# Rebalancing of the opening normalise/transpose stage between ScalarE and VectorE, with retimed weight-difference, prefetch and residual steps

A Trainium2 kernel in raw Bass for eight cores, reviewed for correctness before it was run.

## The reference

~~~python
import numpy as np
import jax
import jax.numpy as jnp
def _softmax(x, axis=-1):
    return jax.nn.softmax(x, axis=axis)
def _gelu(x):
    return jax.nn.gelu(x, approximate=True)
def _silu(x):
    return jax.nn.silu(x)
def _sigmoid(x):
    return jax.nn.sigmoid(x)
def _layernorm(x, axis=-1, eps=1e-5):
    m = jnp.mean(x, axis=axis, keepdims=True)
    v = jnp.var(x, axis=axis, keepdims=True)
    return (x - m) / jnp.sqrt(v + eps)
def _scatter_add(tgt, idx, src, axis=0):
    return tgt.at[idx].add(src)
def _segment_sum(src, seg, n):
    return jax.ops.segment_sum(src, seg, n)
kernel_name = 'mk_recurrent_d1_jaxref_1024_9f5075'
def setup_inputs(seed: int = 0):
    np.random.seed(seed)
    _w = jnp.asarray
    def _L0_attn_setup():
        import jax, jax.numpy as jnp
        import numpy as np
        DECAY_MIN = 0.9
        DECAY_MAX = 0.999
        def _reference_tuple_inner(x, Wq, Wk, Wv, Wo, bo, Wg, bg, decay_param):
            B, L, D = x.shape
            M = Wq.shape[1]
            decay = DECAY_MIN + jax.nn.sigmoid(decay_param) * (DECAY_MAX - DECAY_MIN)
            q = x @ Wq
            k = x @ Wk
            v = x @ Wv
            gates = jax.nn.sigmoid(x @ Wg + bg)[..., 0]
            S0 = jnp.zeros((B, M, M), x.dtype)
            def scan_fn(S, inp):
                q_t, k_t, v_t, g_t = inp
                gk = k_t * g_t[:, None]
                gv = v_t * g_t[:, None]
                S = decay * S + gk[:, :, None] * gv[:, None, :]
                out_t = jnp.einsum('bd,bde->be', q_t, S)
                return (S, out_t)
            S_final, outs = jax.lax.scan(scan_fn, S0, (q.transpose(1, 0, 2), k.transpose(1, 0, 2), v.transpose(1, 0, 2), gates.T))
            outs = outs.transpose(1, 0, 2)
            y = outs @ Wo + bo
            return (y, S_final)
        key = jax.random.key(seed)
        ks = jax.random.split(key, 6)
        B, L, D, M = (8, 4096, 1024, 64)
        s = 0.02
        return {'x': jax.random.normal(ks[0], (B, L, D), jnp.float32), 'Wq': jax.random.normal(ks[1], (D, M), jnp.float32) * s, 'Wk': jax.random.normal(ks[2], (D, M), jnp.float32) * s, 'Wv': jax.random.normal(ks[3], (D, M), jnp.float32) * s, 'Wo': jax.random.normal(ks[4], (M, D), jnp.float32) * s, 'bo': jnp.zeros((D,), jnp.float32), 'Wg': jax.random.normal(ks[5], (D, 1), jnp.float32) * s, 'bg': jnp.zeros((1,), jnp.float32), 'decay_param': jnp.full((1,), 0.5, jnp.float32)}
    _L0_attn_in = _L0_attn_setup()
    def _L0_ffn_setup():
        import jax, jax.numpy as jnp
        import numpy as np
        DIM = 1024
        HIDDEN = 3072
        SCALE = 1.0 / 127.0
        def _dequant(w_int, dtype):
            return w_int.astype(dtype) * jnp.asarray(SCALE, dtype)
        key = jax.random.key(seed)
        k_x, k_g, k_u, k_d = jax.random.split(key, 4)
        x = jax.random.normal(k_x, (4, 2048, DIM), dtype=jnp.float32)
        w_gate = jax.random.randint(k_g, (HIDDEN, DIM), -127, 128, dtype=jnp.int32)
        w_up = jax.random.randint(k_u, (HIDDEN, DIM), -127, 128, dtype=jnp.int32)
        w_down = jax.random.randint(k_d, (DIM, HIDDEN), -127, 128, dtype=jnp.int32)
        return {'x': x, 'w_gate': w_gate, 'w_up': w_up, 'w_down': w_down}
    _L0_ffn_in = _L0_ffn_setup()
    _d = {
        "L0_attn_x": _L0_attn_in["x"],
        "L0_attn_Wq": _L0_attn_in["Wq"],
        "L0_attn_Wk": _L0_attn_in["Wk"],
        "L0_attn_Wv": _L0_attn_in["Wv"],
        "L0_attn_Wo": _L0_attn_in["Wo"],
        "L0_attn_bo": _L0_attn_in["bo"],
        "L0_attn_Wg": _L0_attn_in["Wg"],
        "L0_attn_bg": _L0_attn_in["bg"],
        "L0_attn_decay_param": _L0_attn_in["decay_param"],
        "L0_ffn_w_gate": _L0_ffn_in["w_gate"],
        "L0_ffn_w_up": _L0_ffn_in["w_up"],
        "L0_ffn_w_down": _L0_ffn_in["w_down"],
    }
    _x0 = _d["L0_attn_x"]
    _d["L0_attn_x"] = jax.random.normal(jax.random.fold_in(jax.random.key(seed), 1), (4, 4096, 1024), dtype=_x0.dtype)
    del _x0
    return _d
def reference(L0_attn_x, L0_attn_Wq, L0_attn_Wk, L0_attn_Wv, L0_attn_Wo, L0_attn_bo, L0_attn_Wg, L0_attn_bg, L0_attn_decay_param, L0_ffn_w_gate, L0_ffn_w_up, L0_ffn_w_down):
    def _L0_attn_ref(x, Wq, Wk, Wv, Wo, bo, Wg, bg, decay_param):
        import jax, jax.numpy as jnp
        import numpy as np
        DECAY_MIN = 0.9
        DECAY_MAX = 0.999
        def _reference_tuple_inner(x, Wq, Wk, Wv, Wo, bo, Wg, bg, decay_param):
            B, L, D = x.shape
            M = Wq.shape[1]
            decay = DECAY_MIN + jax.nn.sigmoid(decay_param) * (DECAY_MAX - DECAY_MIN)
            q = x @ Wq
            k = x @ Wk
            v = x @ Wv
            gates = jax.nn.sigmoid(x @ Wg + bg)[..., 0]
            S0 = jnp.zeros((B, M, M), x.dtype)
            def scan_fn(S, inp):
                q_t, k_t, v_t, g_t = inp
                gk = k_t * g_t[:, None]
                gv = v_t * g_t[:, None]
                S = decay * S + gk[:, :, None] * gv[:, None, :]
                out_t = jnp.einsum('bd,bde->be', q_t, S)
                return (S, out_t)
            S_final, outs = jax.lax.scan(scan_fn, S0, (q.transpose(1, 0, 2), k.transpose(1, 0, 2), v.transpose(1, 0, 2), gates.T))
            outs = outs.transpose(1, 0, 2)
            y = outs @ Wo + bo
            return (y, S_final)
        return _reference_tuple_inner(x, Wq, Wk, Wv, Wo, bo, Wg, bg, decay_param)[0]
    def _L0_ffn_ref(x, w_gate, w_up, w_down):
        import jax, jax.numpy as jnp
        import numpy as np
        DIM = 1024
        HIDDEN = 3072
        SCALE = 1.0 / 127.0
        def _dequant(w_int, dtype):
            return w_int.astype(dtype) * jnp.asarray(SCALE, dtype)
        wg = _dequant(w_gate, x.dtype)
        wu = _dequant(w_up, x.dtype)
        wd = _dequant(w_down, x.dtype)
        gate = jnp.einsum('bsd,hd->bsh', x, wg)
        up = jnp.einsum('bsd,hd->bsh', x, wu)
        h = jax.nn.silu(gate) * up
        return jnp.einsum('bsh,dh->bsd', h, wd)
    x = L0_attn_x
    xn = _layernorm(x, axis=-1)
    s = _L0_attn_ref(xn, L0_attn_Wq, L0_attn_Wk, L0_attn_Wv, L0_attn_Wo, L0_attn_bo, L0_attn_Wg, L0_attn_bg, L0_attn_decay_param)
    g = _silu(_L0_ffn_ref(xn, L0_ffn_w_gate, L0_ffn_w_up, L0_ffn_w_down))
    x = x + s * g
    return x
~~~

## The kernel before

This version passed the check below.

Parts that the change does not touch are left out, as marked.

~~~python
import numpy as np
import ml_dtypes
from contextlib import ExitStack
import concourse.bass as bass
import concourse.mybir as mybir
from concourse.bass_utils import run_bass_kernel_spmd
F32 = mybir.dt.float32
F16 = mybir.dt.float16
BF16 = mybir.dt.bfloat16
I32 = mybir.dt.int32
AF = mybir.ActivationFunctionType
OP = mybir.AluOpType
D = 1024
M = 64
H = 3072
N = 2048
NH = N // 2
NCH = N // 128
HCH = NCH // 2
NDC = D // 128
NHC = H // 128
WC = 194
NXS = 4
NGU = 5
NPAIR = NHC // 2
NCST = 64 + 192 + 4 + NCH + 2
QS = float(np.float32(1.0 / 127.0))
HS = 2.0 ** -7
EPS = 1e-5
DECAY_MIN, DECAY_MAX = 0.9, 0.999
SIDE = ("tr", "cw", "kvg", "qkT", "px", "S0", "score", "recur")
PLAIN = [(0, 0), (1, 0), (0, 1), (1, 1)]
DSEQ = [(0, 1), (0, 5), (0, 2), (0, 6), (1, 1), (0, 7), (0, 3), (0, 4), (1, 5), (1, 6), (1, 2), (1, 7), (1, 3), (1, 4)]
DSEQ += [(P, m) for P in range(2, 8) for m in (1, 5, 6, 2, 7, 3, 4)]
def down_stage(half, hooks, norms):
    out = []
    for k, (P, m) in enumerate(DSEQ[28 * half:28 * half + 28]):
        p = P % 4
        sums = lambda *which: [("SD", (P + 1, i)) for i in which] if p < 3 else []
        tail = lambda n: [("dres", (P, n)), ("dst", (P, n))]
        out.append(("dp", (P, m)))
        out += norms.get(k, [])
        behind = []
        if m == 1:
            out.append(("dB", P))
        elif m == 5:
            out.append(("dm5", P))
        elif m == 6:
            out.append(("addD", P))
            if p == 0:
                out += [("SD", (P, 4))] + [("TD", (half, 4, n)) for n in range(3)]
            else:
                out += sums(1, 2)
        elif m == 2:
            out += [("wo", (P, 0)), ("dsilu", (P, 0)), ("dfin", (P, 0))]
            if P != 4:
                behind = tail(0)
        elif m == 7:
            out += [("wo", (P, 1)), ("addM", P)]
            if p == 0:
                out += sums(1, 2)
            out += [("dsilu", (P, 1)), ("dfin", (P, 1))]
            behind = (tail(0) if P == 4 else []) + tail(1)
        elif m == 3:
            out += [("wo", (P, 2)), ("dsilu", (P, 2)), ("dfin", (P, 2))] + sums(3) + tail(2)
        else:
            out += [("tcopy_act", 0)] if P == 0 else []
            out += [("tcopy", 2)] if P == 2 else []
            out += [("dsilu", (P, 3)), ("dfin", (P, 3))] + sums(4) + tail(3)
            if P < 7:
                behind += [("res_load", 2 * P + 2), ("res_load", 2 * P + 3)]
            if P == 1:
                behind += [("tcopy", 1)]
        out += hooks.get(k, []) + behind
    return out
def stage_order():
    order = [("x_load", i) for i in range(8)]
    order += [("decay_0", 0), ("warm", 13), ("gate_load", 0), ("stats", 0), ("norm", 0), ("up_load", 0), ("tr", 0),
              ("warm", 6), ("stats", 1), ("norm", 1), ("tr", 1), ("warm", 3),
              ("stats", 2), ("norm", 2), ("wa_load", 0), ("ev", 0), ("tr", 2), ("warm", 8), ("ev", 1),
              ("stats", 3), ("norm", 3), ("gate_load", 1), ("tr", 3), ("warm", 4),
              ("ev", 2), ("stats", 4), ("norm", 4), ("up_load", 1), ("ev", 3), ("decay_1", 0), ("gate_load", 2)]
    order += [("gate", 0), ("plain", 0), ("up", 0), ("stats", 5), ("norm", 5), ("up_load", 2), ("tr", 4),
              ("stats", 6), ("norm", 6), ("gate_load", 3), ("tr", 5), ("kvg", 0), ("h", 0), ("ev", 4), ("kvg_ev", 0),
              ("kvg", 1), ("kvg", 2), ("tr", 6), ("stats", 7), ("norm", 7), ("up_load", 3), ("ev", 5),
              ("kvg_ev", 1), ("gate", 1), ("plain", 1), ("ev", 6), ("kvg_ev", 2), ("kvg", 3), ("tr", 7),
              ("ev", 7), ("kvg_ev", 3), ("up", 1), ("gate_load", 4), ("up_load", 4), ("px_load", 0)]
    order += [("gate", 2), ("plain", 2), ("up", 2), ("h", 1), ("TS_0", 1), ("h", 2), ("kvg", 4), ("kvg_ev", 4),
              ("px_load", 1)]
    order += [("gate", 3), ("plain", 3), ("up", 3), ("h", 3), ("TS_1", 1), ("kvg", 5), ("kvg_ev", 5),
              ("wd_load", 0), ("wd_load", 1), ("decay_2", 0)]
    slots = [[] for _ in range(4 * NPAIR)]
    slots[4] = [("kvg", 6), ("kvg_ev", 6), ("cw", 0)]
    slots[5] = [("kvg", 7), ("kvg_ev", 7)]
    slots[8] = [("gates_0", 0)]
    slots[10] = [("gates_1", 0)]
    slots[12] = [("kvs_v", 0)]
    slots[16] = [("kvs_k", 0)]
    slots[18] = [("zeros", 0)]
    for i in range(16):
        slots[max(4, 3 + 2 * i)].append(("px_sq", i))
        slots[5 + 2 * i].append(("px", i))
        if i % 2 == 1 and i // 2 + 2 < 8:
            slots[5 + 2 * i].append(("px_load", i // 2 + 2))
    for c in range(HCH):
        slots[10 + 2 * c].append(("qkT", c))
    slots[36] += [("px_gates_0", 0)]
    slots[37] += [("px_gates_1", 0)]
    slots[40] += [("px_gates_2", 0)]
    slots[41] += [("px_scale", 0)]
    slots[42] += [("px_scale", 1)]
    slots[43] += [("S0", 0)]
    slots[44] += [("res_load", 0), ("res_load", 1)]
    for n, pos in enumerate((34, 34, 35, 35, 39, 44)):
        slots[pos].append(("TD", (0, 1, n)))
    slots[45].append(("SD_early", (0, 1)))
    slots[46].append(("SD_early", (0, 2)))
    for k in range(5):
        slots[43 + k] += [("score", k), ("mask", k)]
        if k > 0:
            slots[43 + k].append(("recur", k - 1))
    for pos in range(4, 4 * NPAIR):
        order.append(("win", pos))
        order += slots[pos]
        order += [("wd_load", n) for n in range(2, 12) if 8 + (n - 2) * 7 // 3 == pos]
        order += [("wd_load", n) for n in range(12, NHC) if 30 + (n - 12) * 5 // 4 == pos]
    order += [("x_load", 8 + i) for i in range(NXS)]
    order += [("SD_late", (0, 1)), ("SD_late", (0, 2))] + [("TD", (0, 2, n)) for n in range(3)]
    order += [("SD", (0, 3))] + [("TD", (0, 3, n)) for n in range(3)]
    hooks = {0: [("recur", 4)], 1: [("score", 5), ("mask", 5)], 3: [("recur", 5)], 4: [("score", 6), ("mask", 6)],
             6: [("recur", 6), ("score", 7), ("mask", 7)], 8: [("recur", 7)]}
    hook = lambda k: hooks.setdefault(k, [])
    at = (7, 8, 9, 11, 12, 13, 15, 16)
    norms = {at[j] + 2: [("norm", 8 + j)] for j in range(1, 8)}
    for j in range(8):
        hook(at[j]).append(("stats", 8 + j))
    hook(8).append(("norm", 8))
    for j in range(8):
        if j < 4:
            hook(at[j] + 2).append(("x_load", 12 + j))
        hook(at[j] + 3).extend([("tr", 8 + j), ("ev", 8 + j)])
        hook(18 + j).extend([("kvg", 8 + j), ("kvg_ev", 8 + j)])
    hook(22).extend([("gu_pre", 24), ("gu_pre", 25)])
    hook(24).extend([("gu_pre", 26), ("gu_pre", 27), ("gu_pre", 28)])
    for i in range(4):
        hook(21 + i).append(("T_half", i))
    hook(26).extend([("S_half", 0), ("qkT", 8)])
    hook(27).extend([("S_half", 1), ("qkT", 9)])
    order += down_stage(0, hooks, norms)
    slots = [[] for _ in range(4 * NPAIR)]
    for c in range(2, HCH):
        slots[c].append(("qkT", 8 + c))
    slots[2].append(("gates_0", 1))
    slots[4].append(("gates_1", 1))
    slots[6].append(("kvs_v", 1))
    slots[7].append(("kvs_k", 1))
    for k in range(HCH):
        slots[12 + 3 * k] += [("score", 8 + k), ("mask", 8 + k)]
        slots[14 + 3 * k] += [("recur", 8 + k)]
    slots[40].append(("SD_early", (4, 1)))
    slots[44] += [("SD_early", (4, 2)), ("TD", (1, 2, 0))]
    slots[45].append(("TD", (1, 2, 1)))
    slots[46].append(("TD", (1, 2, 2)))
    for pos in range(4 * NPAIR):
        order += [("win", 4 * NPAIR + pos)] + slots[pos]
    order += [("SD_late", (4, 1)), ("SD_late", (4, 2))] + [("TD", (1, 2, n)) for n in range(3, 6)]
    order += [("SD", (4, 3))] + [("TD", (1, 3, n)) for n in range(3)]
    order += down_stage(1, {}, {})
    return order
def build_nc():
    nc = bass.Bass("TRN2", target_bir_lowering=False)
    xpfm = nc.dram_tensor("xpfm", [8, 128, NDC * 256], F32, kind="ExternalInput").ap()
    xtm = nc.dram_tensor("xtm", [N, D], F32, kind="ExternalInput").ap()
    wall = nc.dram_tensor("wall", [128, NDC * WC], F32, kind="ExternalInput").ap()
    wob = nc.dram_tensor("wob", [M + 1, D], F32, kind="ExternalInput").ap()
    wgu = nc.dram_tensor("wgu", [NHC, 128, 2048], I32, kind="ExternalInput").ap()
    wdt = nc.dram_tensor("wdt", [NHC, 128, 1024], I32, kind="ExternalInput").ap()
    cst = nc.dram_tensor("cst", [128, NCST], F32, kind="ExternalInput").ap()
    out = nc.dram_tensor("out", [N, D], F32, kind="ExternalOutput").ap()
    order = stage_order()
    with ExitStack() as stack:
        E_ = stack.enter_context
        sb = lambda name, shape, dt: E_(nc.sbuf_tensor(name, shape, dt))
        xnT = sb("xnT", [128, NDC * NH], F16)
        wd = sb("wd", [128, NHC * 1024], F16)
        hT = sb("hT", [128, NHC * NH], F16)
        gu = [sb(f"gu{i}", [128, 2048], F16) for i in range(NGU)]
        xs = [sb(f"xs{i}", [128, D], F32) for i in range(NXS)]
        xnt_all = sb("xnt_all", [128, 2 * D], F16)
        xpsq_all = sb("xpsq_all", [128, 2 * D], BF16)
        S_w = [sb(f"S_w{i}", [128, 1024], F16) for i in range(4)]
        m5 = [sb(f"m5_{i}", [128, 512], F32) for i in range(2)]
        wa = sb("wa", [128, NDC * WC], BF16)
        wo = sb("wo", [M + 1, D], BF16)
        qkv = sb("qkv", [128, HCH * 192], BF16)
        kvs = sb("kvs", [128, HCH * 128 + 64], BF16)
        kvp = sb("kvp", [128, NCH * 128], BF16)
        qkT = sb("qkT", [128, HCH * 256], BF16)
        outsa = sb("outsa", [M + 1, NH], BF16)
        pt = [sb(f"pt{i}", [128, 128], BF16) for i in range(2)]
        S_bf = [sb(f"S_bf{i}", [128, 128], BF16) for i in range(2)]
        sg_all = sb("sg_all", [128, 3 * 512], F32)
        xr = [sb(f"xr{i}", [128, D], F32) for i in range(2)]
        con = sb("con", [128, NCST], F32)
        pw = sb("pw", [128, 4 + NCH], F32)
        cwn = sb("cwn", [128, 129], F32)
        bst = [sb(f"bst{i}", [128, 12], F32) for i in range(2)]
        mv = sb("mv", [128, 2 * NCH], F32)
        ve = sb("ve", [128, NCH], F32)
        rs = sb("rs", [128, NCH], F32)
        nb = sb("nb", [128, NCH], F32)
        su = sb("su", [128, 2 * NCH], F32)
        zo = sb("zo", [128, NCH], F32)
        zp = sb("zp", [128, NCH], F32)
        t16 = [sb(f"t16_{i}", [128, NCH], F32) for i in range(6)]
        g8 = sb("g8", [128, NCH], F32)
        gw8 = sb("gw8", [128, NCH], F32)
        gd8 = sb("gd8", [128, NCH], F32)
        e8 = [sb(f"e8_{i}", [128, HCH], F32) for i in range(3)]
        econst = sb("econst", [128, 1], F32)
        mhalf = sb("mhalf", [128, 1], F32)
        dtmp = [sb(f"dtmp{i}", [128, 1], F32) for i in range(3)]
        dcy = sb("dcy", [128, 1], F32)
        tscr = sb("tscr", [128, 1], F32)
        xnt = [xnt_all[:, D * i:D * i + D] for i in range(2)]
        xpsq = [xpsq_all[:, D * i:D * i + D] for i in range(2)]
        SD_home = [xpsq_all[:].bitcast(F16), kvp[:].bitcast(F16)]
        T_w = [t[:].bitcast(F16) for t in xs]
        xp = [t[:].bitcast(BF16) for t in xr]
        sg = [sg_all[:, 512 * i:512 * i + 512] for i in range(3)]
        id16 = con[:, 0:64].bitcast(F16)
        idb, tril, mean_w = (con[:, 64 * i:64 * i + 64].bitcast(BF16) for i in range(1, 4))
        kbf = con[:, 64:256].bitcast(BF16)
        pexp = con[:, 256:260 + NCH]
        decb, bgb = con[:, 260 + NCH:261 + NCH], con[:, 261 + NCH:262 + NCH]
        bank = [E_(nc.psum_tensor(f"bank{i}", [128, 512], F32)) for i in range(8)]
        W_A, W_B, W_D = bank[4:6], bank[0:2], bank[2:4]
        sem = lambda name: E_(nc.semaphore(name))
        ld_const = sem("ld_const")
        ld_wa = sem("ld_wa")
        ld_wo = sem("ld_wo")
        ld_x = [sem(f"ld_x{i}") for i in range(8)]
        ld_xp = [sem(f"ld_xp{i}") for i in range(2)]
        ld_gate = [sem(f"ld_gate{i}") for i in range(NGU)]
        ld_up = [sem(f"ld_up{i}") for i in range(NGU)]
        ld_wd = [sem(f"ld_wd{i}") for i in range(2)]
        ld_tc = [sem(f"ld_tc{i}") for i in range(3)]
        ld_res = [sem(f"ld_res{i}") for i in range(2)]
        st_out = [sem(f"st_out{i}") for i in range(2)]
        pe_cw = sem("pe_cw")
        pe_tr = sem("pe_tr")
        pe_kvg = sem("pe_kvg")
        pe_qkT = sem("pe_qkT")
        pe_px = sem("pe_px")
        pe_S0 = sem("pe_S0")
        pe_score = sem("pe_score")
        pe_recur = sem("pe_recur")
        pe_gate = sem("pe_gate")
        pe_up = sem("pe_up")
        pe_m1 = sem("pe_m1")
        pe_m2 = sem("pe_m2")
        pe_m3 = sem("pe_m3")
        pe_m4 = sem("pe_m4")
        pe_m5 = sem("pe_m5")
        pe_m6 = sem("pe_m6")
        pe_m7 = sem("pe_m7")
        pe_wo = sem("pe_wo")
        pe_dprod = sem("pe_dprod")
        act_norm = sem("act_norm")
        act_xnT = sem("act_xnT")
        act_qkT = sem("act_qkT")
        act_pxsq = sem("act_pxsq")
        act_silu = sem("act_silu")
        act_seed = sem("act_seed")
        act_final = sem("act_final")
        act_dseed = sem("act_dseed")
        dve_const = sem("dve_const")
        dve_dcy = sem("dve_dcy")
        dve_cw = sem("dve_cw")
        dve_bst = sem("dve_bst")
        dve_mv = sem("dve_mv")
        dve_ve = sem("dve_ve")
        dve_xnT = sem("dve_xnT")
        dve_kvg = sem("dve_kvg")
        dve_zn = sem("dve_zn")
        dve_gate = sem("dve_gate")
        dve_kvs = sem("dve_kvs")
        dve_su = sem("dve_su")
        dve_px = sem("dve_px")
        dve_pstep = sem("dve_pstep")
        dve_pve = sem("dve_pve")
        dve_pzn = sem("dve_pzn")
        dve_kvp = sem("dve_kvp")
        dve_S0 = sem("dve_S0")
        dve_mask = sem("dve_mask")
        dve_state = sem("dve_state")
        dve_T = sem("dve_T")
        dve_S = sem("dve_S")
        dve_add = sem("dve_add")
        dve_h = sem("dve_h")
        dve_sg = sem("dve_sg")
        dve_res = sem("dve_res")
        dve_TD = sem("dve_TD")
        dve_SD = sem("dve_SD")
        dve_dadd = sem("dve_dadd")
        pool_dec = sem("pool_dec")
        pool_pw = sem("pool_pw")
        pool_rs = sem("pool_rs")
        pool_nb = sem("pool_nb")
        pool_e = sem("pool_e")
        pool_prs = sem("pool_prs")
        pool_pe = sem("pool_pe")
        pool_res = sem("pool_res")
        pool_zero = sem("pool_zero")
        def x_tile(i):
            if 4 <= i < 8:
                return wd[:, (i + 4) * 2048:(i + 5) * 2048].bitcast(F32)
            return xs[i % NXS][:]
        def x_landed(i):
            return (ld_x[i], 16) if i < 8 else (ld_x[i % NXS], 16 * (i // NXS))
        def xnT_by_act(i):
            return i in (1, 6) or i >= 8
        def xnT_done(i):
            if xnT_by_act(i):
                return act_xnT, sum(xnT_by_act(j) for j in range(i + 1))
            return dve_xnT, sum(not xnT_by_act(j) for j in range(i + 1))
        def read_out(stage, i):
            if stage == "tr":
                return xnT_done(i)
            sem_of = {"cw": dve_cw, "kvg": dve_kvg, "qkT": act_qkT, "px": dve_px, "S0": dve_S0,
                      "score": dve_mask, "recur": dve_state}
            return sem_of[stage], i + 1
        side_bank, side_free, at = {}, {}, [None, None]
        for n, unit in enumerate(u for u in order if u[0] in SIDE and not (u[0] == "tr" and u[1] < 8)):
            side_bank[unit] = bank[6 + n % 2]
            if at[n % 2]:
                side_free[unit] = read_out(*at[n % 2])
            at[n % 2] = unit
        for i in range(8):
            side_bank["tr", i] = bank[2 + i if i < 4 else 4 + i % 2]
        def gu_loads(idx):
            return 16 * (idx // NGU + 1)
        def hcols(hc, n0, n):
            return slice(hc * NH + n0, hc * NH + n0 + n)
        DGROUP = ((0, 0), (1, 1), (0, 1), (1, 0))
        def dprod(P, m):
            return DSEQ.index((P, m)) + 1
        spare = [SD_home[0][:, 1536:2048], SD_home[1][:, 1536:2048], S_w[1][:, 512:1024], S_w[3][:, 512:1024]]
        def TD_home(half, i, d, n):
            if i == 1:
                return wd_cols(d, 1, n)
            if half == 0:
                if i == 2:
                    return xnT[:, d * 512:(d + n) * 512]
                if i == 3 and d >= 8:
                    return spare[d - 8]
                return gu[(4 + d // 4) % NGU if i == 3 else 1 + d // 4][:, d % 4 * 512:(d % 4 + n) * 512]
            if i == 2:
                return gu[(3 + d // 4) % NGU][:, d % 4 * 512:(d % 4 + n) * 512]
            if i == 3 or d < 4:
                c = d if i == 3 else 12 + d
                return xnT[:, c * 512:(c + n) * 512]
            return gu[d // 4][:, d % 4 * 512:(d % 4 + n) * 512]
        def TD_copy(i, d):
            return bass.AP(hT, 2 * d * NH + (i - 2) * 256, [[NHC * NH, 128], [NH, 2], [1, 256]])
        def TD_copied(P, i):
            return (i == 2 and P in (2, 3)) or (i in (3, 4) and P == 3)
        def wd_cols(hc, dh, n):
            if n == 1:
                return wd[:, hc * 1024 + dh * 512:hc * 1024 + dh * 512 + 512]
            return bass.AP(wd, hc * 1024 + dh * 512, [[NHC * 1024, 128], [1024, n], [1, 512]])
        def td_done(half, i):
            return ((6, 9, 12, 15), (6, 21, 24, 27))[half][i - 1]
        def sd_done(P, i):
            return 18 * (P // 4) + 4 * (P % 4) + 2 + i
        def SD_chunks(i, d, n):
            if i < 3:
                return SD_home[i - 1][:, d * 128:(d + n) * 128]
            return S_w[(2 if i == 3 else 0) + d // 8][:, d % 8 * 128:(d % 8 + n) * 128]
        def res_added(f):
            return (pool_res, f + 1) if f < 16 else (dve_res, f - 15)
        D_A, D_B, D_D = bank[4:6], bank[0], bank[2]
        D_WO = [bank[1], bank[3], bank[1], bank[3]]
        block = stack.enter_context(nc.Block())
        @block.tensor
        def _(pe):
            def gate(k):
                hc, nh = PLAIN[k]
                if nh == 0:
                    pe.wait_ge(ld_gate[hc % NGU], gu_loads(hc))
                if hc == 0:
                    pe.wait_ge(*xnT_done((1, 6)[nh]))
                    pe.wait_ge(*xnT_done(nh * 4 + 3))
                if k >= 3:
                    pe.wait_ge(act_silu, k - 2)
                    pe.wait_ge(dve_h, k - 2)
                for dc in range(NDC):
                    mm = pe.matmul(out=bank[2 * (k % 3)][:], lhsT=gu[hc % NGU][:, dc * 128:(dc + 1) * 128],
                                   rhs=xnT[:, dc * NH + nh * 512:dc * NH + nh * 512 + 512],
                                   start=(dc == 0), stop=(dc == NDC - 1))
                mm.then_inc(pe_gate, 1)
            def up(k):
                hc, nh = PLAIN[k]
                if nh == 0:
                    pe.wait_ge(ld_up[hc % NGU], gu_loads(hc))
                for dc in range(NDC):
                    mm = pe.matmul(out=bank[2 * (k % 3) + 1][:],
                                   lhsT=gu[hc % NGU][:, 1024 + dc * 128:1024 + (dc + 1) * 128],
                                   rhs=xnT[:, dc * NH + nh * 512:dc * NH + nh * 512 + 512],
                                   start=(dc == 0), stop=(dc == NDC - 1))
                mm.then_inc(pe_up, 1)
            def product(out, weight, moving, start):
                for d in range(4):
                    mm = pe.matmul(out=out[:], lhsT=weight(d), rhs=moving(d), start=(start and d == 0),
                                   stop=(d == 3), skip_group_check=True)
                return mm
            def win(k):
                g, q = k // 4, k % 4
                w, half, first = g - 1, g // NPAIR, g in (1, NPAIR)
                buf = [gu[(2 * g + i) % NGU] for i in range(2)]
                A = lambda m, r, c: lambda d: buf[r - 1][:, m * 1024 + (4 * c - 4 + d) * 128:
                                                         m * 1024 + (4 * c - 3 + d) * 128]
                B = lambda r, c: lambda d: xnT[:, (4 * r - 4 + d) * NH + (c - 1) * 512:
                                               (4 * r - 4 + d) * NH + c * 512]
                S = lambda i, m: lambda d: S_w[i - 1][:, m * 512 + d * 128:m * 512 + (d + 1) * 128]
                T = lambda i: lambda d: T_w[i - 1][:, d * 512:(d + 1) * 512]
                if q == 0:
                    pe.wait_ge(dve_S, 4 * w + 1)
                    if g == NPAIR:
                        pe.wait_ge(act_final, 15)
                    else:
                        pe.wait_ge(act_silu, 4 * g)
                    product(W_A[0], A(0, 1, 1), B(1, 1), True).then_inc(pe_m1, 1)
                    product(W_D[0], S(1, 0), T(1), True).then_inc(pe_m5, 1)
                    if g == NPAIR:
                        pe.wait_ge(act_final, 16)
                        pe.wait_ge(dve_sg, 16)
                    else:
                        pe.wait_ge(dve_h, 4 * g)
                    product(W_A[1], A(1, 1, 1), B(1, 1), True).then_inc(pe_m1, 1)
                    product(W_D[1], S(1, 1), T(1), True).then_inc(pe_m5, 1)
                elif q == 1:
                    pe.wait_ge(dve_S, 4 * w + 2)
                    pe.wait_ge(act_seed, 4 * w + 1)
                    product(W_A[0], S(2, 0), T(2), False).then_inc(pe_m6, 1)
                    product(W_B[0], A(0, 1, 2), B(2, 1), False).then_inc(pe_m2, 1)
                    pe.wait_ge(act_seed, 4 * w + 3)
                    product(W_A[1], S(2, 1), T(2), False).then_inc(pe_m6, 1)
                    product(W_B[1], A(1, 1, 2), B(2, 1), False).then_inc(pe_m2, 1)
                elif q == 2:
                    if first:
                        pe.wait_ge(dve_S, 4 * w + 4)
                    pe.wait_ge(dve_add, 4 * w + 1)
                    product(W_A[0], S(3, 0), T(3), False).then_inc(pe_m7, 1)
                    product(W_D[0], S(4, 0), B(2, 2), False).then_inc(pe_m3, 1)
                    pe.wait_ge(dve_add, 4 * w + 2)
                    product(W_A[1], S(3, 1), T(3), False).then_inc(pe_m7, 1)
                else:
                    if first:
                        pe.wait_ge(dve_T, 4 * half + 4)
                    pe.wait_ge(dve_add, 4 * w + 3)
                    product(W_A[0], A(0, 2, 2), T(4), False).then_inc(pe_m4, 1)
# ... lines 463 to 470 left out
            def wo_product(P, n):
# ... lines 472 to 478 left out
                pe.matmul(out=D_WO[n][:], lhsT=outsa[:, c % 8 * 128:(c % 8 + 1) * 128],
                          rhs=wo[:, dh * 512:(dh + 1) * 512], start=True, stop=True).then_inc(pe_wo, 1)
            def dp(P, m):
                half, p = P // 4, P % 4
                hblk = lambda r, c: lambda d: hT[:, hcols(12 * (c - 1) + d, (2 * p + r - 1) * 128, 128)]
                wblk = lambda r: lambda d: wd_cols(12 * (r - 1) + d, r - 1, 1)
                B21 = lambda d: wd_cols(12 + d, 0, 1)
                sums = lambda i: lambda d: SD_chunks(i, d, 1)
                tsum = lambda i: lambda d: TD_copy(i, d) if TD_copied(P, i) else TD_home(half, i, d, 1)
                A = D_A[p % 2]
# ... lines 489 to 497 left out
                elif m == 5:
# ... lines 499 to 503 left out
                    pe.wait_ge(dve_SD, sd_done(P, 1))
                    mm = dproduct(D_D, sums(1), tsum(1), True)
                elif m == 6:
                    pe.wait_ge(act_dseed, 2 * P + 1)
# ... lines 508 to 511 left out
                    pe.wait_ge(dve_SD, sd_done(P, 2))
                    mm = dproduct(A, sums(2), tsum(2), False)
                elif m == 2:
                    pe.wait_ge(act_dseed, 2 * P + 1)
                    mm = dproduct(D_B, hblk(1, 2), B21, False)
                elif m == 7:
# ... lines 518 to 522 left out
                    pe.wait_ge(dve_SD, sd_done(P, 3))
                    mm = dproduct(A, sums(3), tsum(3), False)
                elif m == 3:
                    pe.wait_ge(dve_SD, sd_done(P, 4))
                    mm = dproduct(D_D, sums(4), wblk(2), False)
                else:
                    pe.wait_ge(dve_dadd, 2 * P + 2)
# ... lines 530 to 537 left out
            pe.wait_ge(ld_const, 16)
            for stage, i in order:
                ps = side_bank.get((stage, i))
                if (stage, i) in side_free:
                    pe.wait_ge(*side_free[stage, i])
                if stage == "warm":
                    for n in range(i):
                        pe.matmul(out=bank[7][:, 0:384], lhsT=idb, rhs=kbf, start=True, stop=True)
                elif stage == "tr":
                    if 4 <= i < 8:
                        pe.wait_ge(*xnT_done(i - 2))
# ... lines 549 to 628 left out
                elif stage == "dp":
                    dp(*i)
                elif stage == "wo":
                    wo_product(*i)
        @block.vector
        def _(v):
# ... lines 635 to 701 left out
            def TD_sum(half, i, n):
# ... lines 703 to 717 left out
                elif i == 3:
# ... lines 719 to 721 left out
                    else:
                        v.wait_ge(pe_m3, 2 * (2 * NPAIR - 1))
                    for d, c in ([(4 * n, 4)] if half or n < 2 else [(8, 1), (9, 1), (10, 1), (11, 1)]):
                        op = v.tensor_tensor(out=TD_home(half, 3, d, c), in0=TD_home(half, 2, d, c),
                                             in1=wd_cols(d, 0, c), op=OP.subtract)
# ... lines 727 to 736 left out
            def add_C22(P):
                v.wait_ge(pe_dprod, dprod(P, 7))
                v.tensor_tensor(out=m5[P % 2][:], in0=D_A[P % 2][:], in1=m5[P % 2][:],
                                op=OP.add).then_inc(dve_dadd, 1)
            def dfin(P, n):
                r, dh = DGROUP[n]
                f, chunk, cols = 4 * P + n, 2 * P + r, slice(dh * 512, (dh + 1) * 512)
# ... lines 744 to 759 left out
            v.memset(mhalf[:], -0.5).then_inc(dve_const, 1)
            for stage, i in order:
                ps = side_bank.get((stage, i))
                if stage == "stats":
                    v.wait_ge(*x_landed(i))
                    v.bn_stats(out=bst[i % 2][:, 0:6], in_=x_tile(i)[:, 0:512])
# ... lines 766 to 770 left out
                    v.tensor_scalar(out=ve[:, i:i + 1], in0=mv[:, 2 * i + 1:2 * i + 2], scalar1=EPS,
                                    scalar2=None, op0=OP.add).then_inc(dve_ve, 1)
                elif stage == "ev" and not xnT_by_act(i):
                    v.wait_ge(pe_tr, i + 1)
                    v.tensor_copy(out=bass.AP(xnT, (i % 8) * 128, [[NDC * NH, 128], [NH, NDC], [1, 128]]),
                                  in_=side_bank["tr", i].bitcast(F16)[:]).then_inc(dve_xnT, 1)
                elif stage == "decay_1":
                    v.wait_ge(pool_dec, 1)
                    v.tensor_scalar(out=dtmp[1][:], in0=dtmp[0][:], scalar1=1.0, scalar2=None,
# ... lines 780 to 839 left out
                elif stage == "px_gates_0":
                    sums = bass.AP(su, 0, [[2 * NCH, 128], [2, NCH]])
                    squares = bass.AP(su, 1, [[2 * NCH, 128], [2, NCH]])
                    v.wait_ge(dve_px, NCH)
                    v.tensor_scalar(out=t16[0][:], in0=sums, scalar1=1.0 / D, scalar2=None,
                                    op0=OP.mult).then_inc(dve_pstep, 1)
                    v.wait_ge(dve_pstep, 1)
# ... lines 847 to 997 left out
                elif stage == "addM":
                    add_C22(i)
                elif stage == "dfin":
                    dfin(*i)
        @block.scalar
        def _(s):
            def dsilu(P, n):
                f = 4 * P + n
                if n == 1:
# ... lines 1007 to 1015 left out
            s.activation(out=tscr[:], in_=mhalf[:], func=AF.Silu)
            for stage, i in order:
                ps = side_bank.get((stage, i))
                if stage == "norm":
                    s.wait_ge(pool_nb, i + 1)
                    if i >= 2:
                        s.wait_ge(pe_tr, i - 1)
                    s.activation(out=xnt[i % 2], in_=x_tile(i), func=AF.Identity,
                                 scale=rs[:, i:i + 1], bias=nb[:, i:i + 1]).then_inc(act_norm, 1)
                elif stage == "ev" and xnT_by_act(i):
                    s.wait_ge(pe_tr, i + 1)
                    if i == 8:
                        s.wait_ge(pe_dprod, dprod(1, 6))
                        s.wait_ge(ld_tc[0], 16)
                    s.activation(out=bass.AP(xnT, (i % 8) * 128, [[NDC * NH, 128], [NH, NDC], [1, 128]]),
                                 in_=side_bank["tr", i].bitcast(F16)[:], func=AF.Copy).then_inc(act_xnT, 1)
                elif stage == "qkT":
                    c = i % 8
# ... lines 1034 to 1085 left out
                elif stage == "dm5":
                    s.wait_ge(pe_dprod, dprod(i, 5))
                    s.activation(out=m5[i % 2][:], in_=D_D[:], func=AF.Copy).then_inc(act_dseed, 1)
                elif stage == "dsilu":
                    dsilu(*i)
                elif stage == "x_load" and i >= 12:
                    s.wait_ge(act_norm, i - NXS + 1)
# ... lines 1093 to 1098 left out
        def _(g):
# ... lines 1100 to 1102 left out
            def load_up(idx):
                g.dma_start(out=gu[idx % NGU][:, 1024:2048],
                            in_=wgu[idx % NHC][:, 1024:2048]).then_inc(ld_up[idx % NGU], 16)
            for stage, i in order:
                if stage == "gate_load":
                    if i == 0:
                        g.wait_ge(ld_x[0], 16)
                    load_gate(i)
                elif stage == "up_load":
                    load_up(i)
                elif stage == "wa_load":
                    g.dma_start(out=wa[:], in_=wall).then_inc(ld_wa, 16)
                elif stage == "decay_0":
                    g.wait_ge(ld_const, 16)
                    g.wait_ge(dve_const, 1)
                    g.tensor_tensor(out=dtmp[0][:], in0=econst[:], in1=decb,
                                    op=OP.pow).then_inc(pool_dec, 1)
                elif stage == "decay_1":
                    g.wait_ge(dve_dcy, 3)
                    g.tensor_tensor(out=pw[:, 0:4], in0=bass.AP(dcy, 0, [[1, 128], [0, 4]]),
# ... lines 1123 to 1126 left out
                elif stage == "zeros":
# ... lines 1128 to 1132 left out
                    g.wait_ge(pool_zero, 4)
                elif stage == "stats":
                    g.wait_ge(dve_ve, i + 1)
                    g.tensor_tensor(out=rs[:, i:i + 1], in0=ve[:, i:i + 1], in1=mhalf[:],
# ... lines 1137 to 1158 left out
                elif stage == "wd_load":
                    if i == 0:
                        g.dma_start(out=wo[:], in_=wob).then_inc(ld_wo, 16)
                    if i == 16:
                        g.wait_ge(act_norm, 8)
                    g.dma_start(out=wd[:, i * 1024:(i + 1) * 1024],
                                in_=wdt[i]).then_inc(ld_wd[i // 12], 16)
                elif stage == "gu_pre":
                    if i == 24:
                        g.wait_ge(pe_dprod, dprod(2, 7))
# ... lines 1169 to 1197 left out
        def _(y):
            for stage, i in order:
                if stage == "x_load" and i < 12:
                    if i >= 8:
# ... lines 1202 to 1227 left out
_CACHE = {}
# ... lines 1229 to 1307 left out
~~~

## The change

The change shortens the opening of the kernel by dividing the copies of the transposed activations differently: ScalarE now takes chunks 0, 3 and 6 of the first half, and VectorE takes the rest. The opening stage list is reordered to match, so that statistics, normalisation and copies interleave with fewer stalls. It also moves the first `TD` slices one window earlier, the `gu_pre` loads 26 to 28 two products later, and one residual/store tail behind its hooks, to relieve queues at busy moments.

~~~diff
--- before.py
+++ after.py
@@ -61,9 +61,13 @@
                 out += sums(1, 2)
             out += [("dsilu", (P, 1)), ("dfin", (P, 1))]
             behind = (tail(0) if P == 4 else []) + tail(1)
         elif m == 3:
-            out += [("wo", (P, 2)), ("dsilu", (P, 2)), ("dfin", (P, 2))] + sums(3) + tail(2)
+            out += [("wo", (P, 2)), ("dsilu", (P, 2)), ("dfin", (P, 2))] + sums(3)
+            if P == 1:
+                behind = tail(2)
+            else:
+                out += tail(2)
         else:
             out += [("tcopy_act", 0)] if P == 0 else []
             out += [("tcopy", 2)] if P == 2 else []
             out += [("dsilu", (P, 3)), ("dfin", (P, 3))] + sums(4) + tail(3)
@@ -74,13 +78,13 @@
         out += hooks.get(k, []) + behind
     return out
 def stage_order():
     order = [("x_load", i) for i in range(8)]
-    order += [("decay_0", 0), ("warm", 13), ("gate_load", 0), ("stats", 0), ("norm", 0), ("up_load", 0), ("tr", 0),
-              ("warm", 6), ("stats", 1), ("norm", 1), ("tr", 1), ("warm", 3),
-              ("stats", 2), ("norm", 2), ("wa_load", 0), ("ev", 0), ("tr", 2), ("warm", 8), ("ev", 1),
-              ("stats", 3), ("norm", 3), ("gate_load", 1), ("tr", 3), ("warm", 4),
-              ("ev", 2), ("stats", 4), ("norm", 4), ("up_load", 1), ("ev", 3), ("decay_1", 0), ("gate_load", 2)]
+    order += [("decay_0", 0), ("warm", 13), ("gate_load", 0), ("up_load", 0), ("stats", 0), ("norm", 0), ("tr", 0),
+              ("warm", 6), ("stats", 1), ("norm", 1), ("tr", 1), ("warm", 3), ("ev", 0),
+              ("stats", 2), ("norm", 2), ("wa_load", 0), ("tr", 2), ("warm", 8),
+              ("stats", 3), ("norm", 3), ("ev", 1), ("gate_load", 1), ("tr", 3), ("warm", 4),
+              ("ev", 2), ("ev", 3), ("stats", 4), ("norm", 4), ("up_load", 1), ("decay_1", 0), ("gate_load", 2)]
     order += [("gate", 0), ("plain", 0), ("up", 0), ("stats", 5), ("norm", 5), ("up_load", 2), ("tr", 4),
               ("stats", 6), ("norm", 6), ("gate_load", 3), ("tr", 5), ("kvg", 0), ("h", 0), ("ev", 4), ("kvg_ev", 0),
               ("kvg", 1), ("kvg", 2), ("tr", 6), ("stats", 7), ("norm", 7), ("up_load", 3), ("ev", 5),
               ("kvg_ev", 1), ("gate", 1), ("plain", 1), ("ev", 6), ("kvg_ev", 2), ("kvg", 3), ("tr", 7),
@@ -110,9 +114,9 @@
     slots[41] += [("px_scale", 0)]
     slots[42] += [("px_scale", 1)]
     slots[43] += [("S0", 0)]
     slots[44] += [("res_load", 0), ("res_load", 1)]
-    for n, pos in enumerate((34, 34, 35, 35, 39, 44)):
+    for n, pos in enumerate((33, 33, 34, 34, 39, 44)):
         slots[pos].append(("TD", (0, 1, n)))
     slots[45].append(("SD_early", (0, 1)))
     slots[46].append(("SD_early", (0, 2)))
     for k in range(5):
@@ -140,9 +144,9 @@
             hook(at[j] + 2).append(("x_load", 12 + j))
         hook(at[j] + 3).extend([("tr", 8 + j), ("ev", 8 + j)])
         hook(18 + j).extend([("kvg", 8 + j), ("kvg_ev", 8 + j)])
     hook(22).extend([("gu_pre", 24), ("gu_pre", 25)])
-    hook(24).extend([("gu_pre", 26), ("gu_pre", 27), ("gu_pre", 28)])
+    hook(26).extend([("gu_pre", 26), ("gu_pre", 27), ("gu_pre", 28)])
     for i in range(4):
         hook(21 + i).append(("T_half", i))
     hook(26).extend([("S_half", 0), ("qkT", 8)])
     hook(27).extend([("S_half", 1), ("qkT", 9)])
@@ -318,9 +322,9 @@
             return xs[i % NXS][:]
         def x_landed(i):
             return (ld_x[i], 16) if i < 8 else (ld_x[i % NXS], 16 * (i // NXS))
         def xnT_by_act(i):
-            return i in (1, 6) or i >= 8
+            return i in (0, 3, 6) or i >= 8
         def xnT_done(i):
             if xnT_by_act(i):
                 return act_xnT, sum(xnT_by_act(j) for j in range(i + 1))
             return dve_xnT, sum(not xnT_by_act(j) for j in range(i + 1))
~~~

## The check

The check is the build for the chip, then a run in the instruction-level simulator with its race detector on. The run must end, and the outputs must be finite and agree with the reference within bounds. The ways it can end:

A. it passes
B. a data race: two accesses to the same memory (SBUF, PSUM or DRAM) that nothing orders, a PSUM bank conflict among them
C. a semaphore race: a wait that different increments can meet, or an increment or clear that is not ordered with a wait and can change what the wait sees
D. deadlock or hang: instructions wait on each other for ever, whether the build finds the cycle, the simulator stops, or the run times out
E. NaN or inf turns up in an output or on the way
F. wrong values: finite, but they differ from the reference by more than the check allows
G. a read of memory that was never written or still holds another tile's data, or an access out of bounds
H. the build refuses the kernel: no space, an operand or instruction that the hardware rules do not allow, or a check of the builder such as low-precision accumulation
I. the chip stops the program with an error

## The review, before the run

**Chunk ownership of `xnT` (highest risk).** The `ev` stage copies a transposed chunk from PSUM into `xnT`. `xnT_by_act` chooses the engine, and each engine increments its own semaphore, `act_xnT` or `dve_xnT`. The PE consumer is `gate(k)`, whose `rhs` spans 512 columns, that is four chunks. For `hc == 0` it waits twice:

`pe.wait_ge(*xnT_done((1, 6)[nh]))` and `pe.wait_ge(*xnT_done(nh * 4 + 3))`.

This pair is sufficient only if it names the last ScalarE chunk and the last VectorE chunk of the half.

- Old split, `nh = 0`: ScalarE had {1} and VectorE {0, 2, 3}. `xnT_done(1)` gave `act_xnT >= 1` and `xnT_done(3)` gave `dve_xnT >= 3`. All four chunks were covered.
- New split, `nh = 0`: ScalarE has {0, 3} and VectorE {1, 2}. `xnT_done(1)` gives `dve_xnT >= 1`, which is chunk 1 only. `xnT_done(3)` gives `act_xnT >= 2`, which is chunks 0 and 3. Chunk 2 needs `dve_xnT >= 2`, and neither wait asks for it.
- New split, `nh = 1`: `xnT_done(6)` gives `act_xnT >= 3` and `xnT_done(7)` gives `dve_xnT >= 5`. The second half is covered.

The `(1, 6)` in `gate` is not in the diff.

**Can another path order chunk 2 before `gate(0)`?**

- PE work before `gate(0)` is `warm` and `tr` 0 to 3. The visible wait `xnT_done(i - 2)` applies only to `4 <= i < 8`. `tr 4` would wait for `dve_xnT >= 2`, but it is issued after `gate(0)` and `up(0)`.
- VectorE runs `stats 3`, `ev 1`, `ev 2`, `stats 4`. The increment from `ev 1` precedes `ev 2` and says nothing of it.
- ScalarE's `ev 3` waits `pe_tr >= 4` and follows `norm 3`, which needs `stats 3`. That is also before `ev 2`. `norm 4`, which would imply `stats 4` and so `ev 2`, comes after `ev 3` on ScalarE.
- `ld_gate[0]` and `ld_up[0]` are DMA completions unrelated to `ev 2`.

VectorE's write of `xnT` columns 256 to 383 of each `dc` block is therefore unordered with the PE reads in `gate(0)` and `up(0)`. In time, `ev 2` probably finishes first: after `stats 3`, VectorE needs only two copies of 1024 elements per partition, while the other path needs `norm 3`, eight transposes and a ScalarE copy. The values may well be right, but a happens-before detector should still report the pair. If the timing went the other way, the PE would read unwritten SBUF.

**PSUM of the transposes: safe.** `gate(1)`/`up(1)` reuse banks 2 and 3 after `ev 0` (`act_xnT >= 2`) and `ev 1` (`dve_xnT >= 1`). `tr 4` to `tr 7` reuse banks 4 and 5 behind `xnT_done(2)` to `xnT_done(5)`, which are recomputed for the new split. `gate(2)` waits for chunks 6 and 7.

**Deadlock in the new opening: none found.** ScalarE's `ev 0` needs `tr 0`, which needs `norm 0`. `ev 3` needs `tr 3`, which needs `norm 3`, already earlier on ScalarE. VectorE reaches `ev 1` after `stats 3`, whose only visible wait is the input load. Pool issues `up_load 0` before its first statistics step, which adds no wait.

**`TD` one window earlier: looks safe.** VectorE order within `TD` is unchanged, and `px 14` still precedes it at position 33. `wd` chunks below 12 are issued by position 29. The slices at 39 and 44 stay put.

**`gu_pre` 26 to 28 later: looks safe.** Loading later cannot worsen reuse of `gu[1..3]`, and the loads still precede `S_half 0` in the list.

**`tail(2)` behind the hooks for `P == 1`: looks safe.** The hooks at k = 12 are `stats 12`, `tr 10` and `ev 10`. In the code shown, none waits on the delayed residual or store.

**Numerics and shapes.** The same copies run on another engine with the same dtypes. Waits on `act_xnT` or `dve_xnT` in omitted lines could also hold stale counts, but they cannot repair `gate(0)`.

The least trusted place is the pair of waits in `gate` for `nh = 0`.

Chances: A 6%, B 85%, C 1%, D 2%, E 2%, F 1%, G 2%, H 0.5%, I 0.5%.

Forecast: B

## The result

The version failed with a data race.

~~~text
RaceCondition: Single-core race (core 0)
READ(xnT) without proper synchronization with prior op WRITE(xnT) which is DVE instruction #21, but this READ is only synchronized with DVE instructions through #20.
Prior Instruction I-3421 : DVE TensorCopy out=[dt.float16@xnT_set+256:[[8192, 128], [1024, 8], [1, 128]]] in=[dt.float16@bank4_set:[[1024, 128], [1, 1024]]]  update:S[dve_xnT]++1
Current Instruction I-120 :  PE Matmult out=[dt.float32@bank0_set:[[512, 128], [1, 512]]] in=[dt.float16@xnT_set:[[8192, 128], [1, 512]], dt.float16@gu0_set:[[2048, 128], [1, 128]]] start_tensor_calc=True stop_tensor_calc=False tile_size=(128, 128) tile_position=(0, 0) 
~~~

## The repair

A later version passed the same check. Against the failing version:

~~~diff
--- before.py
+++ after.py
@@ -387,19 +387,19 @@
         D_WO = [bank[1], bank[3], bank[1], bank[3]]
         block = stack.enter_context(nc.Block())
         @block.tensor
         def _(pe):
             def gate(k):
                 hc, nh = PLAIN[k]
                 if nh == 0:
                     pe.wait_ge(ld_gate[hc % NGU], gu_loads(hc))
                 if hc == 0:
-                    pe.wait_ge(*xnT_done((1, 6)[nh]))
+                    pe.wait_ge(*xnT_done((2, 6)[nh]))
                     pe.wait_ge(*xnT_done(nh * 4 + 3))
                 if k >= 3:
                     pe.wait_ge(act_silu, k - 2)
                     pe.wait_ge(dve_h, k - 2)
                 for dc in range(NDC):
                     mm = pe.matmul(out=bank[2 * (k % 3)][:], lhsT=gu[hc % NGU][:, dc * 128:(dc + 1) * 128],
                                    rhs=xnT[:, dc * NH + nh * 512:dc * NH + nh * 512 + 512],
                                    start=(dc == 0), stop=(dc == NDC - 1))
                 mm.then_inc(pe_gate, 1)
~~~

## Why

**The fault.** `gate(k)` reads four chunks of `xnT` in one matmul: its `rhs` is 512 columns wide and each chunk is 128. For `hc == 0` it orders itself behind the copies with two waits:

`pe.wait_ge(*xnT_done((1, 6)[nh]))`
`pe.wait_ge(*xnT_done(nh * 4 + 3))`

`xnT_done(i)` returns one semaphore and one count. It covers chunk `i` and the earlier chunks copied by the same engine, and one of the other engine's chunks only where a chain of waits leads from that chunk's copy to the increment. Where both engines copy into a half and nothing else supplies the order, two waits on its chunks cover it only if one names ScalarE's last chunk in it and the other names VectorE's.

The constants `(1, 6)` matched the old `return i in (1, 6) or i >= 8`. In the first half ScalarE had chunk 1 and VectorE had 0, 2 and 3, so the waits were `act_xnT >= 1` and `dve_xnT >= 3`.

The change made it `return i in (0, 3, 6) or i >= 8` and left `gate` alone. ScalarE now has 0 and 3, and VectorE has 1 and 2. `xnT_done(1)` becomes `dve_xnT >= 1`, which is chunk 1. `xnT_done(3)` becomes `act_xnT >= 2`, which is chunks 0 and 3. Chunk 2 needs `dve_xnT >= 2`, and no wait asks for it.

**The message.** The write is a DVE `TensorCopy` to `xnT_set+256` from `bank4_set`. Column 256 is chunk 2, and `side_bank["tr", 2]` is `bank[2 + 2]`, so this is `ev 2`. The read is a matmul into `bank0_set` with `gu0_set` as weights and `start_tensor_calc=True`, the `dc = 0` matmul of `gate(0)`.

The tool says the read is synchronised through DVE #20 and the write is #21. In the stage list, no stage between `ev 1` and `ev 2` shows VectorE work in the printed code. That fits `dve_xnT >= 1` reaching `ev 1` and stopping one instruction short of `ev 2`.

No indirect order appears either. `ev 3` on ScalarE follows `norm 3`, and so `stats 3`. On VectorE, `stats 3` comes before `ev 1` and `ev 2`. The first PE wait that would name chunk 2, `pe.wait_ge(*xnT_done(i - 2))` at `tr 4`, stands after `gate(0)` and `up(0)`.

**The repair.** One line changes: `(1, 6)` becomes `(2, 6)`. For `nh = 0` the first wait is now `dve_xnT >= 2`, which needs the increments of both `ev 1` and `ev 2`. With `act_xnT >= 2`, all four chunks are covered. `up(0)` follows `gate(0)` on the same engine and inherits the order.

For `nh = 1` nothing changes: `act_xnT >= 3` and `dve_xnT >= 5` already covered chunks 4 to 7. The repair adds the missing ordering, so it is a cure and not a silencing.

The other parts of the original change all remain in the version that passed: the reordered opening list, the earlier `TD` slices, the later `gu_pre` loads and the delayed `tail(2)`. None of them had to be undone. The split itself was legitimate; only the pair of waits no longer fitted it.

**Not settled.** The message shows that the two accesses are unordered. It does not show whether the values would have been wrong on a chip. The literal `(2, 6)` must still be kept in step with `xnT_by_act` by hand. Waiting on `xnT_done` for all four chunks of the half would remove that dependence (not run).

## On a chip

It could do harm: if `gate(0)` read chunk 2's columns before VectorE's `ev 2` had written them, the PE would multiply whatever SBUF held there and could produce wrong sums for those 128 tokens. The Trainium skill, in "Trainium Architecture — The Big Picture", says that engines run in parallel, synchronise only through semaphores, and that unsynchronised access to the same memory is a real hazard. How much time separates the two in practice is not shown, so the values might often come out right.

## The review in hindsight

The forecast was right, in letter and in place. The deciding step was to recompute both waits of `gate` under the new split: "`xnT_done(1)` gives `dve_xnT >= 1`, which is chunk 1 only", then "Chunk 2 needs `dve_xnT >= 2`, and neither wait asks for it". It also noted that the constant `(1, 6)` lay outside the diff, and that is the very literal the repair altered.

The review then closed the indirect routes through `tr 4`, `ev 3`, `norm 4` and the weight loads before calling the pair unordered. Its named write, columns 256 to 383, and its named read, `gate(0)`, are the two accesses in the message. Its approval of the `TD`, `gu_pre` and `tail(2)` moves is consistent with the repaired version, which keeps them all and passes. Its remark that `ev 2` probably finishes first is an estimate that the run neither confirms nor refutes.

## What to carry to other kernels

When work is redistributed between two engines that each count on their own semaphore, recompute every consumer's waits as a semaphore and a number, and check that each engine's last producer is named. Look for literals outside the diff that encode the old split; here a helper recomputed its counts correctly while a caller still passed it the wrong index. A later increment on one engine does not by itself order an earlier write on another, however likely the timing makes it; a chain of waits has to lead from that write to the increment.
